# A change to a kernel

A Trainium2 kernel in raw Bass. Each change is traced through the code before it is run; then its result is given, and at the end why.

## The inputs

The reference program's inputs, by name, type and shape:

~~~text
L0_attn_x: float32 [4, 256, 256]
L0_attn_Wq: float32 [256, 256]
L0_attn_Wk: float32 [256, 128]
L0_attn_Wv: float32 [256, 128]
L0_attn_Wo: float32 [256, 256]
L0_attn_lam_q1: float32 [8]
L0_attn_lam_k1: float32 [8]
L0_attn_lam_q2: float32 [8]
L0_attn_lam_k2: float32 [8]
L0_attn_g: float32 [16]
L0_ffn_router_w: float32 [8, 256]
L0_ffn_gate_up_proj: float32 [8, 256, 1024]
L0_ffn_down_proj: float32 [8, 512, 256]
L0_ffn_shared_gate_w: float32 [256, 512]
L0_ffn_shared_up_w: float32 [256, 512]
L0_ffn_shared_down_w: float32 [512, 256]
~~~

## The kernel

This version passes the check below. Parts that the changes do not touch are left out, as marked.

~~~python
from contextlib import ExitStack
import math
import concourse.bass as bass
from concourse import mybir
ALU = mybir.AluOpType
ACT = mybir.ActivationFunctionType
AX_X = mybir.AxisListType.X
F32 = mybir.dt.float32
F32R = mybir.dt.float32r
BF16 = mybir.dt.bfloat16
I32 = mybir.dt.int32
U32 = mybir.dt.uint32
P = 128
BATCH, SEQ, DIM = 4, 256, 256
TILES = BATCH * SEQ // P
HALVES = SEQ // P
KC = DIM // P
EXPERTS, INNER = 8, 512
SHARED = EXPERTS
FC = INNER // P
ROUTED_MAX = TILES + EXPERTS - 1
ROUTED_SLOTS = ROUTED_MAX + 1
HEADS, KV_HEADS = 16, 8
QSUB, KSUB = 2 * HEADS, 2 * KV_HEADS
HD = DIM // HEADS // 2
VD = 2 * HD
SLOT = 32
GROUPS = QSUB // 4
SPAN = 3 * P
LN_EPS, RMS_EPS = 1e-5, 1e-6
LAMBDA_INIT = 0.8 - 0.6 * math.exp(-0.3 * 12)
ALL_GROUPS = BATCH * GROUPS
LAG_B, LAG_PV, LAG_DIF, LAG_SUM, AHEAD = 2, 3, 4, 5, 3
FIRST = 5
RING, RING_T = 8, 4
SET_OF = {("A", 0): 0, ("A", 1): 1, ("B", 0): 0, ("B", 1): 2}
ROWS_A, ROWS_B = 3 * HD, 3 * HD + 2
TURNS = TILES // 2
LESS = (0, 1, TILES, TILES + 1)
N_CONST = 16
N_SMALL, N_LATE = 3, 5 + P // VD
WARM_UP = 4
QK_LIMIT = 2.0 ** 60
N_QKV = DIM + 2 * KV_HEADS * VD
def bass_macaron(nc, x_in, wq, wk, wv, wo, lam_q1, lam_k1, lam_q2, lam_k2, g, router_t, gate_up,
                 down, sh_gate, sh_up, sh_down, ident_in, tables_in, rope_in, out):
    x_rows = x_in.rearrange("b (i p) d -> (b i p) d", p=P)
    out_rows = out.rearrange("b (i p) d -> (b i p) d", p=P)
    with ExitStack() as ctx:
        def sb(name, shape, dt=F32):
            return ctx.enter_context(nc.sbuf_tensor(name, shape, dt))
        def sem(name):
            return ctx.enter_context(nc.semaphore(name))
        w_gu = sb("w_gu", [P, EXPERTS + 1, KC, 2 * INNER])
# ... lines 55 to 57 left out
        w_rt = sb("w_rt", [P, KC, EXPERTS])
        ident = sb("ident", [P, P])
        tables = sb("tables", [P, 4, P], BF16)
        ident_b, mask_ts, mask_st, before = (tables[:, n, :] for n in range(4))
        ones_b = sb("ones_b", [P, P], BF16)
        rope = sb("rope", [P, HALVES, 2, HD])
        iota8 = sb("iota8", [P, EXPERTS])
        steps = sb("steps", [P, ROUTED_MAX + 1])
        steps_128 = sb("steps_128", [P, TILES])
        ones8 = sb("ones8", [P, EXPERTS])
        minus_half = sb("minus_half", [P, 1])
# ... lines 69 to 76 left out
        moved = sb("moved", [P, TILES, DIM])
        stats = sb("stats", [P, TILES, 6])
        mean_var = sb("mean_var", [P, TILES, 2])
        var_eps = sb("var_eps", [P, TILES])
        rstd = sb("rstd", [P, TILES])
# ... lines 82 to 95 left out
        pos_u = sb("pos_u", [P, TILES], U32)
# ... lines 97 to 112 left out
        v_all = sb("v_all", [P, TILES, KV_HEADS * VD])
        v_pad = sb("v_pad", [P, RING, HALVES, SLOT])
        probs = sb("probs", [P, 4, 2, SPAN])
        qk_in = work[:, 0:2, 0:SPAN].rearrange("p a (n d) -> p a n d", d=HD)
        rot_cos = probs[:, 0:2, 0, :].rearrange("p a (n d) -> p a n d", d=HD)
        rot_sin = probs[:, 0:2, 1, :].rearrange("p a (n d) -> p a n d", d=HD)
        q_pad = sb("q_pad", [P, RING, HALVES, 4, SLOT], F32R)
        k_pad = sb("k_pad", [P, RING_T, HALVES, 4, SLOT], F32R)
        ident_r = sb("ident_r", [P, P], F32R)
        qk_t = sb("qk_t", [P, RING_T, 2, SEQ], F32R)
        qm_t = sb("qm_t", [P, 2, SEQ], F32R)
        blk_max = sb("blk_max", [P, 4 * RING_T, 4])
        neg_max = sb("neg_max", [P, HALVES, 4 * RING_T])
        o_t = x_t[:].rearrange("p c t -> p (c t)")
        o_inv = sb("o_inv", [P, HALVES, 4])
        o_sc = sb("o_sc", [P, 2, HALVES, 4, VD])
        o_sq = sb("o_sq", [P, 2, HALVES, 2, VD])
        o_ms = sb("o_ms", [P, TILES * HEADS])
        o_me = sb("o_me", [P, TILES * HEADS])
        o_rs = sb("o_rs", [P, TILES * HEADS])
        attn = moved
        ps = ctx.enter_context(nc.psum_tensor("ps", [P, 8, 512], F32))
        B_GATE, B_UP, B_HT, B_XT, B_Y, B_LOGIT, B_RANK, B_COUNT = range(8)
        B_TURN = (B_HT, B_XT)
        B_MISC, B_O = 6, 7
        slots = nc.dram_tensor("slots", (ROUTED_SLOTS * P, DIM), F32).ap()
        s_x = [sem(f"x_loaded_{f}") for f in range(TURNS)]
        s_gathered = [sem(f"gathered_{j}") for j in range(TILES)]
        s_small = sem("small_loaded")
        s_late = sem("attention_vectors_loaded")
        s_wsh = sem("shared_weights_loaded")
        s_wex = sem("expert_weights_loaded")
        s_watt = sem("attention_weights_loaded")
        s_tables = sem("tables_ready")
        s_const = sem("pool_constants")
        s_zero = sem("slots_zeroed")
        s_lam = sem("lambda_steps")
        s_lame = sem("lambda_exps")
        s_dve = sem("dve_chain")
        s_pool = sem("pool_chain")
        s_stat = sem("ln_stats")
        s_mv = sem("ln_mean_var")
        s_rstd = sem("ln_rstd")
        s_xn = sem("xn_ready")
        s_turn = sem("tiles_turned")
# ... lines 158 to 160 left out
        s_qkv = sem("qkv_done")
        s_clamp = sem("qk_clamped")
        s_vall = sem("v_copied")
        s_cos = sem("cos_parts")
        s_sin = sem("sin_parts")
        s_rot = sem("qk_rotated")
        s_hi = sem("qk_high_parts")
# ... lines 168 to 178 left out
        s_exp = sem("exp_done")
# ... lines 180 to 199 left out
        class Chain:
            def __init__(self, eng, s, base=0, passed=None):
                self.eng, self.s, self.base, self.passed, self.n = eng, s, base, passed, 0
            def step(self, ins):
                self.n += 1
                ins.then_inc(self.s, 1)
                self.eng.wait_ge(self.s, self.base + self.n)
                if self.passed is not None:
                    self.eng.sem_inc(self.passed, 1)
        def one(t, j):
            return t[:, bass.ds(j, 1), :].rearrange("p a d -> p (a d)")
        def rows_of(t, b, g, cols):
            return t[:, bass.ds((b + g // GROUPS) * HALVES, HALVES), cols]
        def attention_steps(eng, step, before_loop=None, after_scores=None):
            for u in range(FIRST):
                step(0, u)
            if before_loop is not None:
                before_loop()
            with eng.Fori(0, BATCH - 1) as b:
                for u in range(FIRST, FIRST + GROUPS):
                    step(b, u)
            for u in range(FIRST + (BATCH - 1) * GROUPS, ALL_GROUPS + LAG_SUM):
                step(0, u)
                if u == ALL_GROUPS + LAG_B - 1 and after_scores is not None:
                    after_scores()
        def tile_count(eng, less=0):
            at = LESS.index(less)
            return eng.value_load(n_tiles[0:1, at:at + 1], min_val=2 * TILES - less,
                                  max_val=TILES + ROUTED_MAX - less)
        @block.sync
        def _(sp):
            sp.dma_start(ident[:], ident_in).then_inc(s_small, 16)
            for f in range(TURNS):
                sp.dma_start(x_res[:, 2 * f:2 * f + 2, :], x_rows[2 * f * P:2 * (f + 1) * P, :]
                             .rearrange("(j p) d -> p j d", p=P)).then_inc(s_x[f], 16)
            sp.dma_start(w_rt[:], router_t.rearrange("(c p) e -> p c e", p=P)).then_inc(s_small, 16)
            sp.dma_start(work[:, 0, :], tables_in.rearrange("p n m -> p (n m)")).then_inc(s_small, 16)
            sp.wait_ge(s_const, 1)
            sp.wait_ge(s_wsh, 16 * 3)
            sp.dma_start(slots.rearrange("(i p) d -> p i d", p=P),
                         zero_row[:].unsqueeze(1).to_broadcast([P, ROUTED_SLOTS, DIM]))\
                .then_inc(s_zero, 16)
            for e in range(EXPERTS):
                sp.dma_start(w_gu[:, e], gate_up[e].rearrange("(c p) f -> p c f", p=P))\
                    .then_inc(s_wex, 16)
                sp.dma_start(w_dn[:, e], down[e].rearrange("(c p) d -> p c d", p=P))\
                    .then_inc(s_wex, 16)
            for w, at in ((wq, 0), (wk, DIM), (wv, DIM + KV_HEADS * VD)):
                sp.dma_start(w_qkv[:, :, at:at + w.shape[1]], w.rearrange("(c p) n -> p c n", p=P))\
                    .then_inc(s_watt, 16)
            sp.dma_start(w_o[:], wo.rearrange("(c p) n -> p c n", p=P)).then_inc(s_watt, 16)
            sp.dma_start(rope[:], rope_in.rearrange("(i p) a d -> p i a d", p=P)).then_inc(s_late, 16)
            for n, v in enumerate((lam_q1, lam_k1, lam_q2, lam_k2)):
                sp.dma_start(lam_in[:, n, :], v.rearrange("(a d) -> a d", a=1).to_broadcast([P, HD]))\
                    .then_inc(s_late, 16)
            for h in range(P // VD):
                sp.dma_start(g_col[h * VD:(h + 1) * VD, :], g.rearrange("(d a) -> d a", a=1))\
                    .then_inc(s_late, 16)
            for k in range(2):
                s = ffn[k]
                sp.wait_ge(s["scattered"], 16 * TILES)
                sp.wait_ge(s["plan_ready"], 2)
                routed, last = tile_count(sp, TILES), tile_count(sp, TILES + 1)
                sp.dma_start(x_tile[:], slots[0:P, :]).then_inc(s["tile_loaded"], 16)
                sp.wait_ge(s["tile_turned"], 1)
                sp.dma_start(x_tile[:], slots[P:2 * P, :]).then_inc(s["tile_loaded"], 16)
                with sp.Fori(1, routed) as r:
                    sp.wait_ge(s["tile_turned"], r + 1)
                    sp.dma_start(x_tile[:], slots[bass.ds((r + 1) * P, P), :])\
                        .then_inc(s["tile_loaded"], 16)
                    sp.wait_ge(s["y_ready"], r + TILES)
                    sp.dma_start(slots[bass.ds((r - 1) * P, P), :], y_tile[:])\
                        .then_inc(s["y_stored"], 16)
                sp.wait_ge(s["y_ready"], routed + TILES)
                sp.dma_start(slots[bass.ds(last * P, P), :], y_tile[:])\
                    .then_inc(s["y_stored"], 16)
            with sp.Fori(0, TILES) as j:
                sp.wait_ge(s_res, 2 * TILES + j + 1)
                sp.dma_start(out_rows[bass.ds(j * P, P), :], one(x_res, j)).then_inc(s_out, 16)
            sp.wait_ge(s_out, 16 * TILES)
        @block.gpsimd
        def _(pool):
            chain = Chain(pool, s_pool)
            pool.memset(zero_row[:], 0.0).then_inc(s_const, 1)
            pool.memset(ones_b[:], 1.0).then_inc(s_const, 1)
            pool.memset(ones8[:], 1.0).then_inc(s_const, 1)
            pool.memset(minus_half[:], -0.5).then_inc(s_const, 1)
            pool.iota(iota8[:], [[1, EXPERTS]], base=-EXPERTS, channel_multiplier=0,
                      allow_small_or_imprecise_dtypes=True).then_inc(s_const, 1)
            pool.iota(steps[:], [[1, ROUTED_MAX + 1]], base=0, channel_multiplier=0,
                      allow_small_or_imprecise_dtypes=True).then_inc(s_const, 1)
            pool.iota(steps_128[:], [[P, TILES]], base=0, channel_multiplier=0,
                      allow_small_or_imprecise_dtypes=True).then_inc(s_const, 1)
            pool.memset(blk_max[:, :, 0:1], 3e38).then_inc(s_const, 1)
            for at, less in enumerate(LESS):
                pool.memset(n_base[:, at:at + 1], float(TILES - less)).then_inc(s_const, 1)
            pool.memset(k_pad[:].bitcast(F32), 1.0).then_inc(s_const, 1)
            pool.memset(q_pad[:].bitcast(F32), 0.0).then_inc(s_const, 1)
            pool.memset(v_pad[:], 0.0).then_inc(s_const, 1)
            pool.wait_ge(s_const, N_CONST - 1)
            pool.memset(v_pad[:, :, :, VD:VD + 1], 1.0).then_inc(s_const, 1)
            pool.wait_ge(s_const, N_CONST)
            def loop_wait(s, value):
                pool.wait_ge(s, value)
                pool.sem_inc(s_passed, 1)
            def rstds(n):
                for j in range(TILES):
                    pool.wait_ge(s_mv, n * TILES + j + 1)
                    chain.step(pool.tensor_scalar(var_eps[:, j:j + 1], mean_var[:, j, 1:2], LN_EPS, None,
                                                  ALU.add))
                    pool.tensor_tensor(rstd[:, j:j + 1], var_eps[:, j:j + 1], minus_half[:], ALU.pow)\
                        .then_inc(s_rstd, 1)
            def route(k):
                s = ffn[k]
                pool.wait_ge(s["score_ready"], 1)
                for j in range(TILES):
                    pool.tensor_tensor(moved[:, j, :], xn[:, j, :],
                                       score[:, j:j + 1].to_broadcast([P, DIM]), ALU.mult)\
                        .then_inc(s["scaled_ready"], 1)
                pool.wait_ge(s["pos_ready"], 1)
                pool.wait_ge(s["scaled_ready"], TILES)
                if k == 0:
                    pool.wait_ge(s_zero, 16)
                for j in range(TILES):
                    pool.indirect_dma_start(
                        out=slots, out_offset=bass.IndirectOffsetOnAxis(ap=pos_u[:, j:j + 1], axis=0),
                        in_=moved[:, j, :], in_offset=None).then_inc(s["scattered"], 16)
                pool.wait_ge(s["plan_ready"], 2)
                routed = tile_count(pool, TILES)
                pool.wait_ge(s["scattered"], 16 * TILES)
                loop_wait(s["y_stored"], routed * 16)
                for j in range(TILES):
                    pool.indirect_dma_start(
                        out=moved[:, j, :], out_offset=None, in_=slots,
                        in_offset=bass.IndirectOffsetOnAxis(ap=pos_u[:, j:j + 1], axis=0))\
                        .then_inc(s_gathered[j], 16)
            def rotary():
                pool.wait_ge(s_late, 16 * N_LATE)
                low, high = slice(0, HD // 2), slice(HD // 2, HD)
                for j in range(TILES):
                    sin = rope[:, j % HALVES, 1:2, :]
                    pool.wait_ge(s_clamp, j + 1)
                    if j >= 2:
                        pool.wait_ge(s_rot, 2 * (j - 1))
                    for to, frm in ((low, high), (high, low)):
                        pool.tensor_tensor(rot_sin[:, j % 2, :, to], qk_in[:, j % 2, :, frm],
                                           sin[:, :, to].to_broadcast([P, QSUB + KSUB, HD // 2]),
                                           ALU.mult).then_inc(s_sin, 1)
            def split(b, g):
                r = g % RING
                qd = slice(4 * (g % GROUPS) * HD, (4 * (g % GROUPS) + 4) * HD)
                q = rows_of(xn, b, g, qd).rearrange("p i (n d) -> p i n d", d=HD)
                k = rows_of(k_all, b, g, qd).rearrange("p i (n d) -> p i n d", d=HD)
                if g >= RING:
                    loop_wait(s_pv, b * GROUPS + g - RING + 1)
                vd = slice(g % GROUPS * VD, (g % GROUPS + 1) * VD)
                pool.tensor_copy(v_pad[:, r, :, 0:VD], rows_of(v_all, b, g, vd)).then_inc(s_hi, 1)
                for at in (0, 2):
                    pool.tensor_copy(q_pad[:, r, :, :, at * HD:(at + 1) * HD], q).then_inc(s_hi, 1)
                for at in (0, 1):
                    pool.tensor_copy(k_pad[:, g % RING_T, :, :, at * HD:(at + 1) * HD], k).then_inc(s_hi, 1)
                loop_wait(s_hi, (b * GROUPS + g + 1) * 5)
                pool.tensor_tensor(q_pad[:, r, :, :, HD:2 * HD], q,
                                   q_pad[:, r, :, :, 0:HD].bitcast(F32), ALU.subtract).then_inc(s_pad, 1)
                pool.tensor_tensor(k_pad[:, g % RING_T, :, :, 2 * HD:3 * HD], k,
                                   k_pad[:, g % RING_T, :, :, 0:HD].bitcast(F32), ALU.subtract).then_inc(s_pad, 1)
            def split_max(b, g):
                r, m = g % RING, slice(4 * (g % RING_T), 4 * (g % RING_T) + 4)
                loop_wait(s_row, b * GROUPS + g + 1)
                pool.tensor_copy(q_pad[:, r, :, :, ROWS_A], neg_max[:, :, m]).then_inc(s_neghi, 1)
                pool.wait_ge(s_neghi, b * GROUPS + g + 1)
                pool.tensor_tensor(q_pad[:, r, :, :, ROWS_A + 1], neg_max[:, :, m],
                                   q_pad[:, r, :, :, ROWS_A].bitcast(F32), ALU.subtract)\
                    .then_inc(s_neg, 1)
            def difference(b, g):
                hd = slice(2 * (g % GROUPS) * VD, (2 * (g % GROUPS) + 2) * VD)
                o = rows_of(attn, b, g, hd).rearrange("p i (n d) -> p i n d", d=VD)
                pair = o_sc[:, g % 2].rearrange("p i (n two) d -> p i n two d", two=2)
                loop_wait(s_scaled, b * GROUPS + g + 1)
                pool.tensor_tensor(o, pair[:, :, :, 0, :], pair[:, :, :, 1, :], ALU.add)\
                    .then_inc(s_dif, 1)
                loop_wait(s_dif, b * GROUPS + g + 1)
                pool.tensor_tensor(o_sq[:, g % 2], o, o, ALU.mult).then_inc(s_sq, 1)
            def attention(b, u):
                if 0 <= u - LAG_DIF < ALL_GROUPS:
                    difference(b, u - LAG_DIF)
                if u + AHEAD < ALL_GROUPS:
                    split(b, u + AHEAD)
                if u < ALL_GROUPS:
                    split_max(b, u)
            rstds(0)
            route(0)
            rstds(1)
            rotary()
            pool.wait_ge(s_rot, 2 * TILES)
            for g in range(AHEAD):
                split(0, g)
            attention_steps(pool, attention)
            rstds(2)
            route(1)
        @block.vector
        def _(dve):
            chain = Chain(dve, s_dve)
            def layernorm(n, arrive):
                for u in range(TILES + 4):
                    if u < TILES:
                        arrive(u)
                    j = u - 1
                    if 0 <= j < TILES:
                        if n > 0:
                            dve.wait_ge(s_res, n * TILES + j + 1 - TILES)
                        dve.bn_stats(stats[:, j, :], x_res[:, j, :]).then_inc(s_stat, 1)
                    j = u - 2
                    if 0 <= j < TILES:
                        dve.wait_ge(s_stat, n * TILES + j + 1)
                        dve.bn_aggr(mean_var[:, j, :], stats[:, j, :]).then_inc(s_mv, 1)
                    j = u - 4
                    if 0 <= j < TILES:
                        dve.wait_ge(s_rstd, n * TILES + j + 1)
                        dve.tensor_scalar(xn[:, j, :], x_res[:, j, :], mean_var[:, j, 0:1],
                                          rstd[:, j:j + 1], ALU.subtract, ALU.mult).then_inc(s_xn, 1)
            def loaded(j):
                if j % 2 == 0:
                    dve.wait_ge(s_x[j // 2], 16)
            def add_routed(k):
                def arrive(j):
                    dve.wait_ge(s_gathered[j], 16 * (k + 1))
                    dve.scalar_tensor_tensor(x_res[:, j, :], moved[:, j, :], 0.5, x_res[:, j, :],
                                             ALU.mult, ALU.add).then_inc(s_res, 1)
                return arrive
            def add_projected(j):
                dve.wait_ge(s_proj, j + 1)
                dve.tensor_tensor(x_res[:, j, :], x_res[:, j, :], ps[:, j % 2, 0:DIM], ALU.add)\
                    .then_inc(s_res, 1)
# ... lines 434 to 448 left out
            def plan(k):
# ... lines 450 to 463 left out
                chain.step(dve.tensor_reduce(pos[:], place2, AX_X, ALU.add))
                dve.tensor_copy(pos_u[:], pos[:]).then_inc(s["pos_ready"], 1)
                wide = [P, ROUTED_MAX + 1, EXPERTS]
                chain.step(dve.tensor_tensor(past, e_end[:].unsqueeze(1).to_broadcast(wide),
# ... lines 468 to 471 left out
                dve.tensor_scalar(n_tiles[:], n_base[:], e_end[:, EXPERTS - 1:EXPERTS], None,
                                  ALU.add).then_inc(s["plan_ready"], 1)
            def experts(k):
                s = ffn[k]
                def shared_x(i, x):
                    dve.wait_ge(s["gate_up_done"], i)
                    dve.tensor_copy(x_t[:].rearrange("p c t -> p (c t)"), x).then_inc(s["tile_t_ready"], 1)
                def turned(i):
                    dve.wait_ge(s["tile_turned"], i - (TILES - 1))
                    dve.wait_ge(s["gate_up_done"], i)
                    dve.tensor_copy(x_t[:], ps[:, B_XT, 0:DIM].rearrange("p (c t) -> p c t", t=P))\
                        .then_inc(s["tile_t_ready"], 1)
                def hidden(i):
                    dve.wait_ge(s["silu_done"], i + 1)
                    dve.wait_ge(s["hidden_turned"], i)
                    dve.tensor_tensor(hid, act_g, ps[:, B_UP, :], ALU.mult)\
                        .then_inc(s["hidden_ready"], 1)
                def add_shared(i, x):
                    dve.wait_ge(s["y_done"], i + 1)
                    dve.scalar_tensor_tensor(x, ps[:, B_Y, 0:DIM], 0.5, x, ALU.mult, ALU.add)\
                        .then_inc(s["y_ready"], 1)
                def copy_routed(i):
                    dve.wait_ge(s["y_done"], i + 1)
                    dve.tensor_copy(y_tile[:], ps[:, B_Y, 0:DIM]).then_inc(s["y_ready"], 1)
                dve.wait_ge(s_turned, (1, 4)[k] * TURNS)
                xs = xn_t[:].rearrange("p t c m -> p t (c m)")
                dve.tensor_copy(x_t[:].rearrange("p c t -> p (c t)"), xs[:, 0, :])\
                    .then_inc(s["tile_t_ready"], 1)
                shared_x(1, xs[:, 1, :])
                hidden(0)
                choose(k)
                shared_x(2, xs[:, 2, :])
                hidden(1)
                add_shared(0, x_res[:, 0, :])
                plan(k)
                with dve.Fori(2, TILES - 1) as i:
                    shared_x(i + 1, one(xs, i + 1))
                    hidden(i)
                    add_shared(i - 1, one(x_res, i - 1))
                turned(TILES)
                hidden(TILES - 1)
                add_shared(TILES - 2, x_res[:, TILES - 2, :])
                turned(TILES + 1)
                hidden(TILES)
                add_shared(TILES - 1, x_res[:, TILES - 1, :])
                n = tile_count(dve)
                turned(TILES + 2)
                hidden(TILES + 1)
                copy_routed(TILES)
                with dve.Fori(TILES + 2, n) as i:
                    turned(i + 1)
                    hidden(i)
                    dve.wait_ge(s["y_stored"], (i - (TILES + 1)) * 16)
                    copy_routed(i - 1)
                dve.wait_ge(s["y_stored"], tile_count(dve, TILES + 1) * 16)
                dve.wait_ge(s["y_done"], n)
                dve.tensor_copy(y_tile[:], ps[:, B_Y, 0:DIM]).then_inc(s["y_ready"], 1)
            def rotary():
                def add(j):
                    dve.wait_ge(s_cos, j + 1)
                    dve.wait_ge(s_sin, 2 * (j + 1))
                    dve.tensor_tensor(q_all[:, j], rot_cos[:, j % 2, 0:QSUB], rot_sin[:, j % 2, 0:QSUB],
                                      ALU.add).then_inc(s_rot, 1)
                    twice = [P, KSUB, 2, HD]
                    dve.tensor_tensor(k_all[:, j].rearrange("p (n u d) -> p n u d", u=2, d=HD),
                                      rot_cos[:, j % 2, QSUB:].unsqueeze(2).to_broadcast(twice),
                                      rot_sin[:, j % 2, QSUB:].unsqueeze(2).to_broadcast(twice),
                                      ALU.add).then_inc(s_rot, 1)
                for j in range(TILES):
                    dve.wait_ge(s_qkv, j + 1)
                    if j >= 2:
                        dve.wait_ge(s_sin, 2 * (j - 1))
                    dve.tensor_scalar(qk_in[:, j % 2].rearrange("p n d -> p (n d)"), ps[:, j % 2, 0:SPAN],
                                      QK_LIMIT, -QK_LIMIT, ALU.min, ALU.max).then_inc(s_clamp, 1)
                    if j >= 1:
                        add(j - 1)
                    dve.wait_ge(s_clamp, j + 1)
                    dve.tensor_tensor(rot_cos[:, j % 2], qk_in[:, j % 2],
                                      rope[:, j % HALVES, 0:1, :].to_broadcast([P, QSUB + KSUB, HD]),
                                      ALU.mult).then_inc(s_cos, 1)
                add(TILES - 1)
            def row_max(b, g):
# ... lines 554 to 564 left out
            def scale(b, g):
                o = ps[:, B_O, SEQ:2 * SEQ].rearrange("p (i r d) -> p i r d", i=HALVES, d=SLOT)
                dve.wait_ge(s_ot, b * GROUPS + g + 1)
                dve.reciprocal(o_inv[:], o[:, :, :, VD]).then_inc(s_inv, 1)
                dve.wait_ge(s_inv, (b * GROUPS + g) * 2 + 1)
                odd = o_inv[:].rearrange("p i (n two) -> p i n two", two=2)[:, :, :, 1]
                dve.tensor_scalar(odd, odd, neg_lam[:], None, ALU.mult).then_inc(s_inv, 1)
                if g >= 2:
                    dve.wait_ge(s_dif, b * GROUPS + g - 1)
# ... lines 574 to 577 left out
            def sum_squares(b, g):
                dve.wait_ge(s_sq, b * GROUPS + g + 1)
                o = o_ms[:].rearrange("p (t n) -> p t n", n=HEADS)
                dve.tensor_reduce(rows_of(o, b, g, slice(2 * (g % GROUPS), 2 * (g % GROUPS) + 2)),
                                  o_sq[:, g % 2], AX_X, ALU.add).then_inc(s_ms, 1)
            def attention(b, u):
                if u < ALL_GROUPS:
                    row_max(b, u)
                if 0 <= u - LAG_SUM < ALL_GROUPS:
                    sum_squares(b, u - LAG_SUM)
                if 0 <= u - LAG_PV < ALL_GROUPS:
                    scale(b, u - LAG_PV)
            def normalise(part):
                tiles = (range(0, TILES - HALVES), range(TILES - HALVES, TILES))[part]
                n = slice(tiles[0] * HEADS, (tiles[-1] + 1) * HEADS)
                dve.wait_ge(s_ms, (tiles[-1] + 1) * GROUPS // HALVES)
                dve.tensor_scalar(o_me[:, n], o_ms[:, n], 1.0 / VD, RMS_EPS, ALU.mult, ALU.add)\
                    .then_inc(s_mean, 1)
                dve.wait_ge(s_root, part + 1)
                chain.step(dve.reciprocal(o_rs[:, n], o_me[:, n]))
                for j in tiles:
                    o = attn[:, j, :].rearrange("p (n d) -> p n d", d=VD)
                    dve.tensor_tensor(o, o, o_rs[:, j * HEADS:(j + 1) * HEADS].unsqueeze(2)
                                      .to_broadcast([P, HEADS, VD]), ALU.mult).then_inc(s_attn, 1)
            dve.memset(tile_expert[:, 0:TILES], SHARED).then_inc(s_dve, 1)
            chain.n += 1
            dve.wait_ge(s_const, N_CONST)
            dve.wait_ge(s_small, 16 * N_SMALL)
            dve.tensor_copy(tables[:].rearrange("p n m -> p (n m)"), work[:, 0, :]).then_inc(s_tables, 1)
            dve.tensor_copy(ident_r[:], ident[:]).then_inc(s_tables, 1)
            layernorm(0, loaded)
            experts(0)
            dve.wait_ge(s_late, 16 * N_LATE)
            pairs = lam_in[:].rearrange("p (n two) d -> p n two d", two=2)
            chain.step(dve.tensor_tensor(lam_pr[:], pairs[:, :, 0, :], pairs[:, :, 1, :], ALU.mult))
            dve.tensor_reduce(lam_s[:], lam_pr[:], AX_X, ALU.add).then_inc(s_lam, 1)
            dve.wait_ge(s_watt, 16 * 4)
            dve.tensor_scalar(w_o[:], w_o[:], g_col[:], 1.0 - LAMBDA_INIT, ALU.mult, ALU.mult)\
                .then_inc(s_wo, 1)
            dve.wait_ge(s_lame, 1)
            chain.step(dve.scalar_tensor_tensor(neg_lam[:], lam_e[:, 1:2], -LAMBDA_INIT, lam_e[:, 0:1],
                                                ALU.add, ALU.subtract))
            layernorm(1, add_routed(0))
            rotary()
            attention_steps(dve, attention, after_scores=lambda: normalise(0))
            normalise(1)
            layernorm(2, add_projected)
            experts(1)
            for j in range(TILES):
                add_routed(1)(j)
        @block.scalar
        def _(act):
# ... lines 630 to 635 left out
            def turned(n, fills=range(TURNS)):
                for f in fills:
                    act.wait_ge(s_turn, n * TURNS + f + 1)
                    act.activation(xn_t[:, 2 * f:2 * f + 2].rearrange("p a c t -> p (a c t)"),
                                   ps[:, B_TURN[f % 2], :], ACT.Copy).then_inc(s_turned, 1)
            def experts(k):
                s = ffn[k]
                def tile(i):
                    act.wait_ge(s["gate_up_done"], i + 1)
                    act.wait_ge(s["hidden_ready"], i)
                    act.activation(act_g, ps[:, B_GATE, :], ACT.Silu).then_inc(s["silu_done"], 1)
                    act.wait_ge(s["hidden_turned"], i + 1)
                    act.wait_ge(s["y_done"], i)
                    act.activation(hid_t.rearrange("p c t -> p (c t)"), ps[:, B_HT, :], ACT.Copy)\
                        .then_inc(s["hidden_t_ready"], 1)
                tile(0)
                act.wait_ge(s["top_ready"], 1)
                act.activation(score[:], top[:], ACT.Sigmoid).then_inc(s["score_ready"], 1)
                tile(1)
                with act.Fori(2, TILES) as i:
                    tile(i)
                act.wait_ge(s["plan_ready"], 2)
                n = tile_count(act)
                with act.Fori(TILES, n) as i:
                    tile(i)
            def copy_v():
                for j in range(TILES):
                    act.wait_ge(s_clamp, j + 1)
                    act.activation(v_all[:, j, :],
                                   ps[:, j % 2, SPAN:N_QKV],
                                   ACT.Copy).then_inc(s_vall, 1)
            def roots(part):
                n = (slice(0, (TILES - HALVES) * HEADS), slice((TILES - HALVES) * HEADS, None))[part]
                act.wait_ge(s_mean, part + 1)
                act.activation(o_me[:, n], o_me[:, n], ACT.Sqrt).then_inc(s_root, 1)
            def copy_qk(b, g):
                act.wait_ge(s_fill, b * GROUPS + g + 1)
                act.activation(qk_t[:, g % RING_T].rearrange("p a t -> p (a t)"), ps[:, B_MISC, :], ACT.Copy)\
                    .then_inc(s_filc, 1)
            def copy_qm(b, g):
                act.wait_ge(s_qm, b * GROUPS + g + 1)
                act.activation(qm_t[:, g % 2, :], ps[:, B_MISC, 0:SEQ], ACT.Copy).then_inc(s_qmc, 1)
            def copy_o(b, g):
                act.wait_ge(s_pv, b * GROUPS + g + 1)
                act.activation(o_t, ps[:, B_O, 0:SEQ], ACT.Copy).then_inc(s_oc, 1)
            def exponentials(b, g):
                for h in range(2):
                    st = SET_OF["B", h]
                    act.wait_ge(s_bscore, (b * GROUPS + g) * 2 + h + 1)
                    act.activation(probs[:, (2 * g + h) % 4], ps[:, 2 * st:2 * st + 2, 0:SPAN],
                                   ACT.Exp, scale=HD ** -0.5).then_inc(s_exp, 1)
            def attention(b, u):
                if 0 <= u - LAG_B < ALL_GROUPS:
                    copy_qm(b, u - LAG_B)
# ... lines 690 to 702 left out
            copy_qk(0, 1)
            attention_steps(act, attention, after_scores=lambda: roots(0))
            turned(2, range(TURNS - 1))
            roots(1)
# ... lines 707 to 710 left out
        def _(pe):
            def turn(n, src, ready, fills=range(TURNS)):
                for f in fills:
                    ready(f)
                    if n * TURNS + f >= 2:
                        pe.wait_ge(s_turned, n * TURNS + f - 1)
                    for m in range(2 * KC):
                        j, c = 2 * f + m // KC, m % KC
                        ins = pe.transpose(ps[:, B_TURN[f % 2], m * P:(m + 1) * P],
                                           src[:, j, c * P:(c + 1) * P], ident[:])
                    ins.then_inc(s_turn, 1)
            def ln_ready(n):
                return lambda f: pe.wait_ge(s_xn, n * TILES + 2 * f + 2)
            def logits(k):
                s = ffn[k]
                for j in range(TILES):
                    for c in range(KC):
                        ins = pe.matmul(ps[:, B_LOGIT, j * EXPERTS:(j + 1) * EXPERTS], xn_t[:, j, c, :],
                                        w_rt[:, c, :], start=(c == 0), stop=(c == KC - 1))
                ins.then_inc(s["logits_done"], 1)
            def ranks(k):
                s = ffn[k]
                pe.wait_ge(s["onehot_ready"], 1)
                for d in range(TILES):
                    pe.matmul(ps[:, B_RANK, d * EXPERTS:TILES * EXPERTS], before if d == 0 else ones_b[:],
                              onehot_b[:, 0:TILES - d].rearrange("p t e -> p (t e)"),
                              start=(d == 0), stop=(d == TILES - 1), skip_group_check=True)
                for j in range(TILES):
                    ins = pe.matmul(ps[:, B_COUNT, 0:EXPERTS], ones_b[:], onehot_b[:, j, :],
                                    start=(j == 0), stop=(j == TILES - 1))
                ins.then_inc(s["ranks_done"], 1)
            def experts(k):
                s = ffn[k]
                def turn_x(i):
                    pe.wait_ge(s["tile_loaded"], (i - (TILES - 1)) * 16)
                    pe.wait_ge(s["tile_t_ready"], i)
                    for c in range(KC):
                        ins = pe.transpose(ps[:, B_XT, c * P:(c + 1) * P], x_tile[:, c * P:(c + 1) * P],
                                           ident[:])
                    ins.then_inc(s["tile_turned"], 1)
                def gate_up_of(i, w):
# ... lines 752 to 758 left out
                def turn_hidden(i):
                    pe.wait_ge(s["hidden_ready"], i + 1)
                    pe.wait_ge(s["hidden_t_ready"], i)
                    for c in range(FC):
                        ins = pe.transpose(ps[:, B_HT, c * P:(c + 1) * P], hid[:, c * P:(c + 1) * P],
                                           ident[:])
                    ins.then_inc(s["hidden_turned"], 1)
                def down_of(i, w):
                    pe.wait_ge(s["hidden_t_ready"], i + 1)
                    pe.wait_ge(s["y_ready"], i)
                    for c in range(FC):
                        ins = pe.matmul(ps[:, B_Y, 0:DIM], hid_t[:, c, :], w(c),
                                        start=(c == 0), stop=(c == FC - 1))
                    ins.then_inc(s["y_done"], 1)
                def shared_gu(c, h):
                    return w_gu[:, SHARED, c, h * INNER:(h + 1) * INNER]
                def shared_dn(c):
                    return w_dn[:, SHARED, c, :]
                def gu(e):
                    return lambda c, h: w_gu[:, bass.ds(e, 1), c, h * INNER:(h + 1) * INNER]\
                        .rearrange("p a n -> p (a n)")
                def dn(e):
                    return lambda c: w_dn[:, bass.ds(e, 1), c, :].rearrange("p a n -> p (a n)")
# ... lines 782 to 816 left out
            def qkv():
                pe.wait_ge(s_watt, 16 * 4)
                for j in range(TILES):
                    pe.wait_ge(s_turned, TURNS + j // 2 + 1)
                    if j >= 2:
                        pe.wait_ge(s_vall, j - 1)
                    for c in range(KC):
                        ins = pe.matmul(ps[:, j % 2, :], xn_t[:, j, c, :], w_qkv[:, c, :],
                                        start=(c == 0), stop=(c == KC - 1))
                    ins.then_inc(s_qkv, 1)
            def scores(b, kind, g, h):
                st = SET_OF[kind, h]
                mask = mask_ts if kind == "A" else mask_st
                for m in range(2):
                    bank = ps[:, 2 * st + m, :]
                    pe.matmul(bank.rearrange("p (a c) -> p a c", a=2)[:, :, 0:P], ident_b,
                              mask.unsqueeze(1).to_broadcast([P, 2, P]), start=True, stop=False,
                              skip_group_check=True)
                for part in range(2):
                    for m in range(2):
                        r = SLOT * (2 * h + m)
                        bank = ps[:, 2 * st + m, :]
                        if kind == "A":
                            rows = slice(r, r + ROWS_A)
                            w = qk_t[rows, g % RING_T, 0, part * P:(part + 1) * P]
                            x = qk_t[rows, g % RING_T, 1, 0:(part + 1) * P]
                            o = bank[:, 0:P] if part == 0 else bank[:, P:SPAN]
                        else:
                            rows = slice(r, r + ROWS_B)
                            w = qk_t[rows, g % RING_T, 1, part * P:(part + 1) * P]
                            x = qm_t[rows, g % 2, part * P:SEQ]
                            o = bank[:, 0:SEQ] if part == 0 else bank[:, SEQ:SPAN]
                        ins = pe.matmul(o, w, x, start=False, stop=True, skip_group_check=True)
                ins.then_inc(s_ascore if kind == "A" else s_bscore, 1)
            def turn_pads(g, keys):
                for i in range(HALVES):
                    pad = k_pad[:, g % RING_T, i] if keys else q_pad[:, g % RING, i]
                    w = pad.rearrange("p n s -> p (n s)")
                    at = (HALVES * keys + i) * P
                    ins = pe.matmul(ps[:, B_MISC, at:at + P], w, ident_r[:], start=True, stop=True,
                                    skip_group_check=True)
                return ins
            def turn_qk(b, g):
                pe.wait_ge(s_pad, (b * GROUPS + g + 1) * 2)
                if g >= 1:
                    pe.wait_ge(s_filc, b * GROUPS + g)
                turn_pads(g, 0)
                turn_pads(g, 1).then_inc(s_fill, 1)
            def p_v(b, g):
                pe.wait_ge(s_exp, (b * GROUPS + g) * 2 + 2)
                if g >= 1:
                    pe.wait_ge(s_scaled, b * GROUPS + g)
                for i in range(HALVES):
                    for r in range(4):
                        pr = probs[:, (2 * g + r // 2) % 4, r % 2, :]
# ... lines 872 to 875 left out
            def turn_o(b, g):
                pe.wait_ge(s_oc, b * GROUPS + g + 1)
                for i in range(HALVES):
                    ins = pe.transpose(ps[:, B_O, SEQ + i * P:SEQ + (i + 1) * P], o_t[:, i * P:(i + 1) * P],
                                       ident[:])
                ins.then_inc(s_ot, 1)
            def attention(b, u):
                g_b, g_pv = u - LAG_B, u - LAG_PV
                with_b, with_pv = 0 <= g_b < ALL_GROUPS, 0 <= g_pv < ALL_GROUPS
                if u < ALL_GROUPS:
                    pe.wait_ge(s_filc, b * GROUPS + u + 1)
                    if g_b >= 1:
                        pe.wait_ge(s_exp, (b * GROUPS + g_b) * 2 - 1)
                    elif u >= 1:
                        pe.wait_ge(s_max, 2 * u - 1)
                    scores(b, "A", u, 0)
                    if u >= 1:
                        pe.wait_ge(s_max, (b * GROUPS + u) * 2)
                    scores(b, "A", u, 1)
                if with_b:
                    pe.wait_ge(s_neg, b * GROUPS + g_b + 1)
                    if u + 1 < ALL_GROUPS:
                        pe.wait_ge(s_filc, b * GROUPS + u + 2)
                    turn_pads(g_b, 0).then_inc(s_qm, 1)
                if with_pv:
                    p_v(b, g_pv)
                if with_b:
                    pe.wait_ge(s_qmc, b * GROUPS + g_b + 1)
                    if u < ALL_GROUPS:
                        pe.wait_ge(s_max, (b * GROUPS + u) * 2 + 1)
                    else:
                        pe.wait_ge(s_exp, (b * GROUPS + g_b) * 2 - 1)
                    scores(b, "B", g_b, 0)
                if with_pv:
                    turn_o(b, g_pv)
                if with_b:
                    if g_b >= 1:
                        pe.wait_ge(s_exp, (b * GROUPS + g_b) * 2)
                    scores(b, "B", g_b, 1)
                if u + 2 < ALL_GROUPS:
                    turn_qk(b, u + 2)
            def full_clock():
                pe.wait_ge(s_exp, (FIRST - LAG_B) * 2 - 1)
                for _ in range(WARM_UP):
                    pe.matmul(ps[:, 2 * SET_OF["A", 0], :], ident[:], w_gu[:, SHARED, 0, 0:INNER],
                              start=True, stop=True)
            def turn_attn(fills):
                turn(2, attn, lambda f: pe.wait_ge(s_attn, 2 * f + 2), fills)
            def project(tiles):
                pe.wait_ge(s_wo, 1)
                for j in tiles:
                    pe.wait_ge(s_turned, 2 * TURNS + j // 2 + 1)
                    if j >= 2:
                        pe.wait_ge(s_res, TILES + j - 1)
                    for c in range(KC):
                        ins = pe.matmul(ps[:, j % 2, 0:DIM], xn_t[:, j, c, :], w_o[:, c, :],
                                        start=(c == 0), stop=(c == KC - 1))
                    ins.then_inc(s_proj, 1)
            pe.wait_ge(s_small, 16 * N_SMALL)
            pe.wait_ge(s_const, N_CONST)
            pe.wait_ge(s_tables, 2)
            turn(0, xn, ln_ready(0))
            experts(0)
            turn(1, xn, ln_ready(1))
            qkv()
            turn_qk(0, 0)
            turn_qk(0, 1)
            attention_steps(pe, attention, full_clock)
            turn_attn(range(TURNS - 1))
            project(range(0, TILES - HALVES))
            turn_attn(range(TURNS - 1, TURNS))
            project(range(TILES - HALVES, TILES))
            turn(3, xn, ln_ready(2))
            experts(1)
_INS = ["L0_attn_x", "L0_attn_Wq", "L0_attn_Wk", "L0_attn_Wv", "L0_attn_Wo", "L0_attn_lam_q1",
        "L0_attn_lam_k1", "L0_attn_lam_q2", "L0_attn_lam_k2", "L0_attn_g", "L0_ffn_router_w",
        "L0_ffn_gate_up_proj", "L0_ffn_down_proj", "L0_ffn_shared_gate_w", "L0_ffn_shared_up_w",
        "L0_ffn_shared_down_w"]
def _constants():
    import numpy as np
    at = np.arange(P)
    hidden = np.float32(-3e38)
    tables = np.stack([np.eye(P), np.where(at[None, :] > at[:, None], hidden, 0.0),
                       np.where(at[:, None] > at[None, :], hidden, 0.0),
                       at[:, None] < at[None, :]], axis=1).astype(np.float32)
    freq = (1.0 / 10000.0 ** (np.arange(0, HD, 2, dtype=np.float32) / HD)).astype(np.float32)
    angle = np.arange(SEQ, dtype=np.float32)[:, None] * freq[None, :]
    cos, sin = np.cos(angle), np.sin(angle)
    rope = np.stack([np.concatenate([cos, cos], 1), np.concatenate([sin, -sin], 1)], axis=1)
    return {"ident": np.eye(P, dtype=np.float32), "tables": tables, "rope": rope.astype(np.float32)}
def kernel(**inputs):
    import numpy as _np
# ... lines 968 to 975 left out
    for name, a in given.items():
        a = _np.ascontiguousarray(a)
        arrays[f"in_{name}_dram"] = a
        args.append(nc.dram_tensor(f"in_{name}_dram", a.shape, _mybir.dt.from_np(a.dtype), kind="ExternalInput").ap())
    args.append(nc.dram_tensor("out_0_dram", (BATCH, SEQ, DIM), F32, kind="ExternalOutput").ap())
# ... lines 981 to 984 left out
~~~

## The check

Each version is built for the chip and then run in the instruction-level simulator with its race detector on. The run must end, and the outputs must be finite and agree with the reference within bounds. A version can fail by a data race, a semaphore race, a deadlock, NaN or inf, wrong values, a read of memory that it has not written, or a refusal by the build. The simulator fills memory that was never written with NaN and refuses most reads of bytes that still belong to an earlier tile.

## Change 1, to the kernel above

~~~diff
--- before.py
+++ after.py
@@ -38,8 +38,8 @@
 TURNS = TILES // 2
 LESS = (0, 1, TILES, TILES + 1)
 N_CONST = 16
-N_SMALL, N_LATE = 3, 5 + P // VD
-WARM_UP = 4
+N_SMALL, N_LATE = 2, 5 + P // VD
+WARM_UP = (3, 1, 1, 1, 1, 1, 0)
 QK_LIMIT = 2.0 ** 60
 N_QKV = DIM + 2 * KV_HEADS * VD
 def bass_macaron(nc, x_in, wq, wk, wv, wo, lam_q1, lam_k1, lam_q2, lam_k2, g, router_t, gate_up,
@@ -138,6 +138,7 @@
         slots = nc.dram_tensor("slots", (ROUTED_SLOTS * P, DIM), F32).ap()
         s_x = [sem(f"x_loaded_{f}") for f in range(TURNS)]
         s_gathered = [sem(f"gathered_{j}") for j in range(TILES)]
+        s_ident = sem("identity_loaded")
         s_small = sem("small_loaded")
         s_late = sem("attention_vectors_loaded")
         s_wsh = sem("shared_weights_loaded")
@@ -228,7 +229,7 @@
                                   max_val=TILES + ROUTED_MAX - less)
         @block.sync
         def _(sp):
-            sp.dma_start(ident[:], ident_in).then_inc(s_small, 16)
+            sp.dma_start(ident[:], ident_in).then_inc(s_ident, 16)
             for f in range(TURNS):
                 sp.dma_start(x_res[:, 2 * f:2 * f + 2, :], x_rows[2 * f * P:2 * (f + 1) * P, :]
                              .rearrange("(j p) d -> p j d", p=P)).then_inc(s_x[f], 16)
@@ -302,13 +303,12 @@
             def loop_wait(s, value):
                 pool.wait_ge(s, value)
                 pool.sem_inc(s_passed, 1)
-            def rstds(n):
-                for j in range(TILES):
-                    pool.wait_ge(s_mv, n * TILES + j + 1)
-                    chain.step(pool.tensor_scalar(var_eps[:, j:j + 1], mean_var[:, j, 1:2], LN_EPS, None,
-                                                  ALU.add))
-                    pool.tensor_tensor(rstd[:, j:j + 1], var_eps[:, j:j + 1], minus_half[:], ALU.pow)\
-                        .then_inc(s_rstd, 1)
+            def rstd_of(n, j):
+                pool.wait_ge(s_mv, n * TILES + j + 1)
+                chain.step(pool.tensor_scalar(var_eps[:, j:j + 1], mean_var[:, j, 1:2], LN_EPS, None,
+                                              ALU.add))
+                pool.tensor_tensor(rstd[:, j:j + 1], var_eps[:, j:j + 1], minus_half[:], ALU.pow)\
+                    .then_inc(s_rstd, 1)
             def route(k):
                 s = ffn[k]
                 pool.wait_ge(s["score_ready"], 1)
@@ -328,23 +328,15 @@
                 routed = tile_count(pool, TILES)
                 pool.wait_ge(s["scattered"], 16 * TILES)
                 loop_wait(s["y_stored"], routed * 16)
-                for j in range(TILES):
-                    pool.indirect_dma_start(
-                        out=moved[:, j, :], out_offset=None, in_=slots,
-                        in_offset=bass.IndirectOffsetOnAxis(ap=pos_u[:, j:j + 1], axis=0))\
-                        .then_inc(s_gathered[j], 16)
-            def rotary():
-                pool.wait_ge(s_late, 16 * N_LATE)
-                low, high = slice(0, HD // 2), slice(HD // 2, HD)
-                for j in range(TILES):
-                    sin = rope[:, j % HALVES, 1:2, :]
-                    pool.wait_ge(s_clamp, j + 1)
-                    if j >= 2:
-                        pool.wait_ge(s_rot, 2 * (j - 1))
-                    for to, frm in ((low, high), (high, low)):
-                        pool.tensor_tensor(rot_sin[:, j % 2, :, to], qk_in[:, j % 2, :, frm],
-                                           sin[:, :, to].to_broadcast([P, QSUB + KSUB, HD // 2]),
-                                           ALU.mult).then_inc(s_sin, 1)
+                behind = 4
+                for j in range(TILES + behind * (k == 0)):
+                    if j < TILES:
+                        pool.indirect_dma_start(
+                            out=moved[:, j, :], out_offset=None, in_=slots,
+                            in_offset=bass.IndirectOffsetOnAxis(ap=pos_u[:, j:j + 1], axis=0))\
+                            .then_inc(s_gathered[j], 16)
+                    if k == 0 and j >= behind:
+                        rstd_of(1, j - behind)
             def split(b, g):
                 r = g % RING
                 qd = slice(4 * (g % GROUPS) * HD, (4 * (g % GROUPS) + 4) * HD)
@@ -363,6 +355,21 @@
                                    q_pad[:, r, :, :, 0:HD].bitcast(F32), ALU.subtract).then_inc(s_pad, 1)
                 pool.tensor_tensor(k_pad[:, g % RING_T, :, :, 2 * HD:3 * HD], k,
                                    k_pad[:, g % RING_T, :, :, 0:HD].bitcast(F32), ALU.subtract).then_inc(s_pad, 1)
+            def rotary():
+                pool.wait_ge(s_late, 16 * N_LATE)
+                low, high = slice(0, HD // 2), slice(HD // 2, HD)
+                for j in range(TILES):
+                    if j in (3, 5, 7):
+                        pool.wait_ge(s_rot, 2 * HALVES)
+                        split(0, (j - 3) // 2)
+                    sin = rope[:, j % HALVES, 1:2, :]
+                    pool.wait_ge(s_clamp, j + 1)
+                    if j >= 2:
+                        pool.wait_ge(s_rot, 2 * (j - 1))
+                    for to, frm in ((low, high), (high, low)):
+                        pool.tensor_tensor(rot_sin[:, j % 2, :, to], qk_in[:, j % 2, :, frm],
+                                           sin[:, :, to].to_broadcast([P, QSUB + KSUB, HD // 2]),
+                                           ALU.mult).then_inc(s_sin, 1)
             def split_max(b, g):
                 r, m = g % RING, slice(4 * (g % RING_T), 4 * (g % RING_T) + 4)
                 loop_wait(s_row, b * GROUPS + g + 1)
@@ -387,15 +394,14 @@
                     split(b, u + AHEAD)
                 if u < ALL_GROUPS:
                     split_max(b, u)
-            rstds(0)
+            for j in range(TILES):
+                rstd_of(0, j)
             route(0)
-            rstds(1)
             rotary()
             pool.wait_ge(s_rot, 2 * TILES)
-            for g in range(AHEAD):
-                split(0, g)
             attention_steps(pool, attention)
-            rstds(2)
+            for j in range(TILES):
+                rstd_of(2, j)
             route(1)
         @block.vector
         def _(dve):
@@ -601,11 +607,11 @@
                                       .to_broadcast([P, HEADS, VD]), ALU.mult).then_inc(s_attn, 1)
             dve.memset(tile_expert[:, 0:TILES], SHARED).then_inc(s_dve, 1)
             chain.n += 1
+            layernorm(0, loaded)
             dve.wait_ge(s_const, N_CONST)
             dve.wait_ge(s_small, 16 * N_SMALL)
             dve.tensor_copy(tables[:].rearrange("p n m -> p (n m)"), work[:, 0, :]).then_inc(s_tables, 1)
             dve.tensor_copy(ident_r[:], ident[:]).then_inc(s_tables, 1)
-            layernorm(0, loaded)
             experts(0)
             dve.wait_ge(s_late, 16 * N_LATE)
             pairs = lam_in[:].rearrange("p (n two) d -> p n two d", two=2)
@@ -723,6 +729,8 @@
                 return lambda f: pe.wait_ge(s_xn, n * TILES + 2 * f + 2)
             def logits(k):
                 s = ffn[k]
+                if k == 0:
+                    pe.wait_ge(s_small, 16 * N_SMALL)
                 for j in range(TILES):
                     for c in range(KC):
                         ins = pe.matmul(ps[:, B_LOGIT, j * EXPERTS:(j + 1) * EXPERTS], xn_t[:, j, c, :],
@@ -730,6 +738,9 @@
                 ins.then_inc(s["logits_done"], 1)
             def ranks(k):
                 s = ffn[k]
+                if k == 0:
+                    pe.wait_ge(s_const, N_CONST)
+                    pe.wait_ge(s_tables, 2)
                 pe.wait_ge(s["onehot_ready"], 1)
                 for d in range(TILES):
                     pe.matmul(ps[:, B_RANK, d * EXPERTS:TILES * EXPERTS], before if d == 0 else ones_b[:],
@@ -888,6 +899,8 @@
                         pe.wait_ge(s_exp, (b * GROUPS + g_b) * 2 - 1)
                     elif u >= 1:
                         pe.wait_ge(s_max, 2 * u - 1)
+                    if u < FIRST:
+                        full_clock(WARM_UP[u + 1])
                     scores(b, "A", u, 0)
                     if u >= 1:
                         pe.wait_ge(s_max, (b * GROUPS + u) * 2)
@@ -914,9 +927,8 @@
                     scores(b, "B", g_b, 1)
                 if u + 2 < ALL_GROUPS:
                     turn_qk(b, u + 2)
-            def full_clock():
-                pe.wait_ge(s_exp, (FIRST - LAG_B) * 2 - 1)
-                for _ in range(WARM_UP):
+            def full_clock(n):
+                for _ in range(n):
                     pe.matmul(ps[:, 2 * SET_OF["A", 0], :], ident[:], w_gu[:, SHARED, 0, 0:INNER],
                               start=True, stop=True)
             def turn_attn(fills):
@@ -931,16 +943,16 @@
                         ins = pe.matmul(ps[:, j % 2, 0:DIM], xn_t[:, j, c, :], w_o[:, c, :],
                                         start=(c == 0), stop=(c == KC - 1))
                     ins.then_inc(s_proj, 1)
-            pe.wait_ge(s_small, 16 * N_SMALL)
-            pe.wait_ge(s_const, N_CONST)
-            pe.wait_ge(s_tables, 2)
+            pe.wait_ge(s_ident, 16)
             turn(0, xn, ln_ready(0))
             experts(0)
             turn(1, xn, ln_ready(1))
             qkv()
+            pe.wait_ge(s_vall, TILES)
+            full_clock(WARM_UP[0])
             turn_qk(0, 0)
             turn_qk(0, 1)
-            attention_steps(pe, attention, full_clock)
+            attention_steps(pe, attention)
             turn_attn(range(TURNS - 1))
             project(range(0, TILES - HALVES))
             turn_attn(range(TURNS - 1, TURNS))
~~~

### Trace

1. Hunks in order.
- Constants: `N_SMALL` goes from 3 to 2. `WARM_UP` becomes a tuple of 7.
- New semaphore `s_ident`. The `ident` DMA increments it instead of `s_small`.
- Pool: `rstds(n)` becomes `rstd_of(n, j)`. In `route(0)` the gathers interleave with `rstd_of(1, j - 4)`.
- Pool: `rotary` moves below `split` and calls `split(0, 0..2)` before tiles 3, 5 and 7. The three splits after the final `s_rot` wait go away.
- DVE: `layernorm(0, loaded)` moves ahead of the `s_const`/`s_small` waits and the two table copies.
- PE: `logits(0)` waits `s_small`. `ranks(0)` waits `s_const` and `s_tables`. The prologue waits only `s_ident`.
- PE: `full_clock(n)` writes bank 0, after `s_vall >= 8` (3 matmuls) and inside steps u = 0..4. The `before_loop` call and its `s_exp` wait go.

2. Counts. `s_small` still receives `w_rt` and the tables, 2 DMAs = 32 = `16 * N_SMALL`. `s_ident` receives 16. No count is out of reach. `WARM_UP[u + 1]` for u = 0..4 reads indices 1..5 and index 0 is used once, all within a length of 7.

3. Who orders `ident` before each reader? PE waits `s_ident, 16` before `turn(0, ...)`, which covers PE. DVE also reads it: `dve.tensor_copy(ident_r[:], ident[:])`. The DVE waits before it are now `s_x`, `s_stat`, `s_rstd`, `s_const` and `s_small >= 32`. None counts the ident DMA, and none comes back from PE; the Pool side of `s_rstd` waits only `s_const`, `s_mv` and its own chain. Formerly `s_small >= 48` included ident.

4. Can queue order stand in for that wait? The Trainium skill's DMA page says completion is not FIFO per issuing engine, but that a semaphore increment lands after every earlier write from that same SDMA engine. `ident`, `w_rt` and the tables all have 128 partitions outermost, so each appears to use 16 engines. On that shape the data would probably have landed physically. No semaphore edge expresses this, though, so a checker that orders by semaphores sees an unordered DMA write and DVE read. This is a strong suspicion, not fully certain.

5. `layernorm(0)` before the constants: it reads `x_res` after `s_x[f] >= 16` and `rstd` after `s_rstd`. Pool passes `s_const >= 16` before computing `rstd` with `minus_half`. It needs nothing from `tables` or `ones_b`. PE's `ranks(0)` now waits for both table copies (`s_tables >= 2`) and all constants before using `before` and `ones_b`. Later readers `ident_b`, `mask_ts` and `ident_r` follow on PE. `logits(0)` has its wait for `w_rt`. Covered.

6. Does the gather/rstd interleave deadlock? At j = 4 Pool has issued gathers 0..4, then waits `s_mv >= 9`. DVE gives that at u = 2 of `layernorm(1)`, after `arrive(0..2)`. DVE at u = 4 needs gather 4 (issued), then `s_rstd >= 9`, which Pool supplies. At j = 7 Pool needs `s_mv >= 12`, DVE's u = 5, gathers 0..5 issued. At j = 8..11 all gathers are out. It runs through.

7. Warm-up matmuls on bank 0. Before the first three, `s_vall >= 8` means ACT has copied all tiles, each after `s_clamp`, so both ACT and DVE have finished reading bank 0. At u = 0 only PE has touched it since. At u = 1 the wait is `s_max >= 1`, at u = 2 `s_max >= 3`. At u = 3, g_b = 1 gives `s_exp >= 1`, and at u = 4 `s_exp >= 3`. These precede `full_clock`, as they precede the scores. The next `start=True` mask matmul clears the bank again. The `ident` and `w_gu` dtypes match the old use. No conflict shows.

8. Early `split(0, 0)` at Pool's j = 3. It reads tiles 0 and 1 of `xn`, `k_all` and `v_all`. `pool.wait_ge(s_rot, 2 * HALVES)` is `s_rot >= 4`, meaning `add(0)` and `add(1)` have finished, which covers q and k. Does the DVE reach `add(1)`? It runs at DVE j = 2 and needs `s_sin >= 4`, given by Pool tiles 0 and 1, so there is no hang.

9. Does the same wait cover `v_all`? Its writer is ACT: `act.wait_ge(s_clamp, j + 1)`, then the Copy, then `s_vall`. Pool never waits `s_vall`, so an indirect path is needed. `s_rot = 4` comes from DVE in iteration j = 2, after `dve.wait_ge(s_qkv, 3)`. PE's third qkv increment follows `pe.wait_ge(s_vall, j - 1)` with j = 2, that is `s_vall >= 1`. So only v tile 0 is known to be copied. Pool's `s_clamp >= 3` comes from the same DVE iteration and gives no more.

10. Tile 1's copy is known only through `s_vall >= 2`, which PE waits before qkv of tile 3. DVE passes that at `s_qkv >= 4`, its j = 3. Pool's first link to it is `pool.wait_ge(s_clamp, 4)`, placed after the split. Inside `split`, `g >= RING` is false, and the first instruction is `pool.tensor_copy(v_pad[:, r, :, 0:VD], rows_of(v_all, b, g, vd))`, reading `v_all[:, 0:2, 0:16]`. ACT's write of `v_all[:, 1, :]` and this read have no ordering edge on any printed path. The old code waited `s_rot >= 16`, hence `s_qkv >= 8` and `s_vall >= 6`, which covered tile 1.

11. The splits at j = 5 and j = 7 follow `s_clamp >= 5` and `>= 7`, hence `s_vall >= 3` and `>= 5`, so tiles 0 and 1 are ordered. `q_pad`, `k_pad` and `v_pad` do not overlap `probs` or `work` in the printed declarations. Only `split(0, 0)` is exposed.

12. Other places: part of the PE `experts` order, `choose` and `plan` is left out. The `v_all` gap holds from the printed waits. ACT will usually finish that copy in time, so values may be right, but the accesses are unordered. The `ident` read by DVE is met earlier and is a second missing edge, softened by same-engine DMA ordering. Both lead to the same forecast: the race detector should report a data race, first on `ident` if it ignores DMA queue order, otherwise on `v_all` tile 1.

Verdict before the run: it fails with a data race (chance of passing: 7 in 100).

### Result

The version failed with a data race.

~~~text
RaceCondition: Single-core race (core 0)
READ(v_all) without proper synchronization with prior op WRITE(v_all) which is Activation instruction #55, but this READ is only synchronized with Activation instructions through #54.
Prior Instruction I-2158 : ACT Activation wait:S[qk_clamped]>=2 out=[dt.float32@v_all_set+128:[[1024, 128], [1, 128]]] in=[dt.float32@ps_set+896:[[4096, 128], [1, 128]], 0, 1, 0] func=ActivationFunctionType.Copy  update:S[v_copied]++1
Current Instruction I-414 :  PL TensorCopy wait:S[qk_rotated]>=4 out=[dt.float32@v_pad_set:[[512, 128], [32, 2], [1, 16]]] in=[dt.float32@v_all_set:[[1024, 128], [128, 2], [1, 16]]]  update:S[qk_high_parts]++1
~~~

## Trying a fix

Step 10 found it: I-2158 is the copy of `v_all` tile 1, Activation #55; Pool's I-414, in `split(0, 0)`, has only `S[qk_rotated]>=4`, reaching #54. Pool must wait `s_vall >= HALVES`; the DVE's `ident` read (step 3) gets its own `s_ident` wait.

~~~diff
--- before.py
+++ after.py
@@ -362,4 +362,5 @@
                     if j in (3, 5, 7):
                         pool.wait_ge(s_rot, 2 * HALVES)
+                        pool.wait_ge(s_vall, HALVES)
                         split(0, (j - 3) // 2)
                     sin = rope[:, j % HALVES, 1:2, :]
@@ -612,4 +613,5 @@
             dve.wait_ge(s_small, 16 * N_SMALL)
             dve.tensor_copy(tables[:].rearrange("p n m -> p (n m)"), work[:, 0, :]).then_inc(s_tables, 1)
+            dve.wait_ge(s_ident, 16)
             dve.tensor_copy(ident_r[:], ident[:]).then_inc(s_tables, 1)
             experts(0)
~~~

ACT alone increments `s_vall`, in order, so a count of 2 covers tiles 0 and 1, all that the three early splits read. ACT needs only `s_clamp >= 2` for them, which the DVE has already given, so no cycle arises. The `s_ident` count of 16 depends on one DMA. The remaining risk is a fault later in attention that the stopped run hid, such as an alias in a left-out line; the printed waits show none. Chance of passing: 88 in 100.

The patched version passed the check.

The pass confirms that the reported race is gone; the patched version was not run on a chip. Waiting for both copies at `pool.wait_ge(s_vall, HALVES)` cures it and keeps the early splits. "Pool must wait `s_vall >= HALVES`" is too strong: `split(0, 0)` placed after `pool.wait_ge(s_clamp, 4)` would also be ordered. The DVE's `s_ident` wait was not tested alone; it repeats order that `s_small >= 32` already gave, since the three DMAs use the same 16 engines.

## Why change 1 failed

The rule comes from the message: a read must be ordered after its own writer's instruction, here ACT's copy of tile 1. In the earlier passing kernel the splits stood behind `pool.wait_ge(s_rot, 2 * TILES)`, which covered that copy without naming ACT.

A chip is exposed too: the Trainium skill's overview says engines synchronize only through semaphores. If ACT's copy comes late, `v_pad` gets stale values.

The trace in hindsight. The forecast of a data race was right, and by a real cause. Steps 9 and 10 decided it, and their counts hold.

Step 12 is false where it says the `ident` read "is a second missing edge", and the suspicion in step 4 that a checker would flag it was not borne out. In the failing run the DVE's `dve.tensor_copy(ident_r[:], ident[:])` comes before its increments of `s_rot`, so it had run, without a report, before the read that was reported. For the chip, step 4's own argument holds: these DMAs split over the same 16 engines, and by the Trainium skill's DMA page each engine's increment lands after its earlier writes.

The patched version's pass settles, for the simulator only, the interleave of step 6 and the warm-up of step 7, which leaned on the left-out `row_max`. Step 11's no-overlap claim looked only at printed declarations.

To carry over. When a block is moved earlier behind a smaller wait count, check each operand's own writer: follow the new count back through every engine and see how many of that writer's increments it still implies, since the old, larger count may have covered a producer it never named.
